# A change to a kernel

A Trainium2 kernel in Tile. Each change is traced through the code before it is run; then its result is given, and at the end why.

## The kernel

This version passes the check below.

~~~python
from contextlib import ExitStack
import numpy as np
import concourse.bass as bass
import concourse.tile as tile
from concourse import mybir
from concourse.masks import make_identity
from concourse._compat import with_exitstack
F32 = mybir.dt.float32
BF16 = mybir.dt.bfloat16
I32 = mybir.dt.int32
AF = mybir.ActivationFunctionType
ALU = mybir.AluOpType
AX = mybir.AxisListType
P = 128
BLK = 16
QW = 512
EPS = 1e-5
EXPO = 0x7F800000
LEAD = 2
NE, NM, NX = 2, 3, 2
PITCH_FF = 50000.0
PITCH_FF_LAST = 29000.0
PITCH_QK = 36000.0
PITCH_W = 20000.0
MARGIN = 600.0
CALLS = (1, 0, 0, 2)
class Pace:
    def __init__(self):
        self.now = 0.0
        self.free = {"v": 0.0, "s": 0.0, "g": 0.0}
    def on(self, engine, ns, ready=0.0):
        t = max(self.free[engine], self.now, ready) + ns
        self.free[engine] = t
        return t
    def v(self, n, ready=0.0):
        return self.on("v", n / 0.96 + 66.0, ready)
    def s(self, n, ready=0.0):
        return self.on("s", n / 1.2 + 90.0, ready)
    def g(self, n, ready=0.0):
        return self.on("g", 2.11 * n + 145.0, ready)
class Side:
    def __init__(self, pace):
        self.pace = pace
        self.streams = []
    def add(self, gen, first=False):
        self.streams.insert(0 if first else len(self.streams), [gen, 0.0, first])
    def step(self, e):
        got = next(e[0], True)
        self.streams.remove(e)
        if got is not True:
            e[1] = got + MARGIN if got else 0.0
            self.streams.insert(0 if e[2] else len(self.streams), e)
    def call(self, n):
        for e in list(self.streams):
            if e[1] <= self.pace.now and (e[2] or n > 0):
                n -= not e[2]
                self.step(e)
    def drain(self, until=lambda: False):
        while self.streams and not until():
            e = min(self.streams, key=lambda e: e[1])
            self.pace.now = max(self.pace.now, e[1]) + 100.0
            self.step(e)
class Banks:
    def __init__(self, pace, make, n):
        self.pace, self.make = pace, make
        self.free = [0.0] * n
        self.k = 0
    def want(self):
        while self.free[self.k % len(self.free)] > self.pace.now:
            yield min(self.free[self.k % len(self.free)], self.pace.now + 2000.0)
    def take(self):
        k = self.k % len(self.free)
        self.k += 1
        self.free[k] = float("inf")
        def done(t):
            self.free[k] = t + MARGIN
        return self.make(), done
@with_exitstack
def tile_attn_fp4ffn_postln(
    ctx: ExitStack,
    tc: tile.TileContext,
    x: bass.AP,
    xT: bass.AP,
    sinT: bass.AP,
    cosT: bass.AP,
    w_qk: bass.AP,
    w_v: bass.AP,
    b_qk: bass.AP,
    b_v: bass.AP,
    w_proj: bass.AP,
    b_proj: bass.AP,
    w_gate: bass.AP,
    w_up: bass.AP,
    w_down: bass.AP,
    out: bass.AP,
):
    nc = tc.nc
    B, N, C = x.shape
    DH, NR = sinT.shape
    FF = w_gate.shape[0]
    HD = DH // 2
    H = C // DH
    NG = 2
    HG = H // NG
    NT = N // P
    NQ = N // QW
    TQ = QW // P
    CC = C // P
    PRE = N - NR
    RB = PRE // QW
    FC = -(-FF // P)
    FH = FF // 2
    WR = 88
    NWR = FF // WR
    SCALE = 1.0 / float(np.sqrt(DH))
    KR = 6 * DH
    KS = KR + 3
    DV = DH + 1
    NQP, NKP, NKL = 3, 3, 9
    assert DH == BLK and HG * DH == P and NQ == 4 and FF % WR == 0 and FH <= QW
    PS = bass.MemoryType.PSUM
    pace = Pace()
    side = Side(pace)
    const = ctx.enter_context(tc.tile_pool(name="const", bufs=1))
    dram = ctx.enter_context(tc.tile_pool(name="dram", bufs=2, space=bass.MemoryType.DRAM))
    ps_e = ctx.enter_context(tc.tile_pool(name="ps_e", bufs=NE, space=PS))
    ps_m = ctx.enter_context(tc.tile_pool(name="ps_m", bufs=NM, space=PS))
    ps_o = ctx.enter_context(tc.tile_pool(name="ps_o", bufs=1, space=PS))
    ps_x = ctx.enter_context(tc.tile_pool(name="ps_x", bufs=NX, space=PS))
    banks = Banks(pace, lambda: ps_x.tile([P, QW], F32, tag="bank", name="bank"), NX)
    def mm(out, lhsT, rhs, start, stop):
        nc.tensor.matmul(out, lhsT=lhsT, rhs=rhs, start=start, stop=stop)
        n = int(np.prod(rhs.shape[1:]))
        pace.now += n / 2.4 + 2.5 if rhs.dtype == BF16 else n / 0.6 + 10.0
    def flip(out, in_, idn):
        nc.tensor.transpose(out, in_, idn)
        pace.now += 60.0 if in_.dtype == BF16 else 110.0
    wp = const.tile([P, CC, C], F32, name="wp")
    bp = const.tile([P, C], F32, name="bp")
    wgu = const.tile([P, 2, CC, FF], F32, name="wgu")
    wd = const.tile([P, FC, C], F32, name="wd")
    ident = const.tile([P, P], F32, name="ident")
    identb = const.tile([P, P], BF16, name="identb")
    nhalf = const.tile([P, 1], F32, name="nhalf")
    bvc = const.tile([P, CC], F32, name="bvc")
    qps = [const.tile([KS, N], BF16, name=f"qp{i}") for i in range(NQP)]
    kps = [const.tile([KS, N], BF16, name=f"kp{i}") for i in range(NKP)]
    vps = [const.tile([P, NT, H, DV], F32, name=f"vp{i}") for i in range(2)]
    po = ps_o.tile([P, QW], F32, name="po")
    wk = ctx.enter_context(tc.tile_pool(name="wk", bufs=2))
    pp = ctx.enter_context(tc.tile_pool(name="pp", bufs=8))
    op = ctx.enter_context(tc.tile_pool(name="op", bufs=2))
    rp = ctx.enter_context(tc.tile_pool(name="rp", bufs=2))
    fw = ctx.enter_context(tc.tile_pool(name="fw", bufs=2))
    early = ExitStack()
    ec = early.enter_context(tc.tile_pool(name="ec", bufs=1))
    ew = early.enter_context(tc.tile_pool(name="ew", bufs=2))
    T0 = RB * QW
    wqk = ec.tile([P, CC, 2, NG, P], F32, name="wqk")
    bqk = ec.tile([P, 2, NG], F32, name="bqk")
    wv = ec.tile([P, CC, C], F32, name="wv")
    cos_sb = ec.tile([P, N - T0], F32, name="cos_sb")
    sin_sb = ec.tile([P, N - T0], F32, name="sin_sb")
    def load_xT(b, blk):
        t = ew.tile([P, CC, QW], F32, tag="xt", name="xt")
        nc.sync.dma_start(
            out=t, in_=xT[b, :, blk * QW : (blk + 1) * QW].rearrange("(c p) n -> p c n", p=P)
        )
        return t
    first_xT = load_xT(0, 0)
    nc.scalar.dma_start(out=wqk, in_=w_qk.rearrange("(c p) s g m -> p c s g m", p=P))
    nc.scalar.dma_start(out=bqk, in_=b_qk)
    if PRE > T0:
        nc.gpsimd.memset(cos_sb[:, : PRE - T0], 1.0)
        nc.gpsimd.memset(sin_sb[:, : PRE - T0], 0.0)
    for src, dst in ((cosT, cos_sb), (sinT, sin_sb)):
        for half in range(2):
            nc.scalar.dma_start(
                out=dst[half * P // 2 : (half + 1) * P // 2, PRE - T0 :],
                in_=src[half * HD : (half + 1) * HD, :]
                .rearrange("(u d) n -> u d n", u=1)
                .broadcast_to([HG, HD, NR]),
            )
    nc.vector.tensor_scalar(sin_sb[: P // 2], sin_sb[: P // 2], -1.0, None, ALU.mult)
    nc.scalar.dma_start(out=wv, in_=w_v.rearrange("(c p) f -> p c f", p=P))
    nc.scalar.dma_start(out=wp, in_=w_proj.rearrange("(c p) f -> p c f", p=P))
    nc.scalar.dma_start(out=bp, in_=b_proj.partition_broadcast(P))
    nc.scalar.dma_start(out=bvc, in_=b_v.rearrange("(c p) -> p c", p=P))
    make_identity(nc, ident)
    nc.gpsimd.tensor_copy(identb, ident)
    nc.gpsimd.memset(nhalf, -0.5)
    for t in kps:
        nc.gpsimd.memset(t[KR:KS, :], 1.0)
    for t in vps:
        nc.gpsimd.memset(t[:, :, :, DH], 1.0)
    nc.vector.memset(po, 0.0)
    def quantize(src, y, rows, nb, eng=None):
        n = nb * BLK
        tt = nc.vector if eng else nc.gpsimd
        cost = pace.v if eng else pace.g
        def blocks(t):
            return t.rearrange("p (n k) -> p n k", k=BLK)
        def wide(t):
            return t[:rows].rearrange("p (n u) -> p n u", u=1).broadcast_to([rows, nb, BLK])
        sc = fw.tile([P, FF // BLK], F32, tag="sc", name="sc")[:, :nb]
        inv = fw.tile([P, FF // BLK], F32, tag="inv", name="inv")[:, :nb]
        m = fw.tile([P, FF], F32, tag="qm", name="qm")[:rows, :n]
        nc.vector.tensor_reduce(sc[:rows], blocks(src), AX.X, ALU.max, apply_absolute_value=True)
        pace.v(n)
        yield
        nc.vector.tensor_scalar(sc[:rows], sc[:rows], 1.0 / 6.0, 1e-12, ALU.mult, ALU.max)
        nc.vector.reciprocal(inv[:rows], sc[:rows])
        nc.vector.tensor_scalar(inv[:rows], inv[:rows], 1.0 - 2.0**-22, None, ALU.mult)
        t = pace.v(3 * 100)
        tt.tensor_tensor(blocks(y), blocks(src), wide(inv), ALU.mult)
        yield cost(n, t)
        nc.vector.tensor_scalar(m.bitcast(I32), y.bitcast(I32), EXPO, None, ALU.bitwise_and)
        nc.vector.tensor_scalar(m, m, 1.0, 1.5 * 2.0**22, ALU.max, ALU.mult)
        t = pace.v(n)
        tt.tensor_tensor(y, y, m, ALU.add)
        cost(n, t)
        if eng:
            yield
        tt.tensor_tensor(y, y, m, ALU.subtract)
        cost(n)
        tt.tensor_tensor(blocks(y), blocks(y), wide(sc), ALU.mult)
        yield cost(n)
    def prepare_weights():
        for m, w in enumerate((w_gate, w_up)):
            for r in range(NWR):
                start = pace.now
                nat = fw.tile([P, C], F32, tag="xr", name="wn")
                nc.sync.dma_start(out=nat[:WR], in_=w[r * WR : (r + 1) * WR, :])
                nq = fw.tile([P, FF], F32, tag="qy", name="wq")[:, :C]
                yield pace.now + 3000.0
                yield from quantize(nat[:WR], nq[:WR], WR, C // BLK)
                yield from banks.want()
                pt, done = banks.take()
                for c in range(CC):
                    flip(pt[:, c * WR : (c + 1) * WR], nq[:WR, c * P : (c + 1) * P], ident[:WR, :WR])
                nc.scalar.copy(
                    wgu[:, m, :, r * WR : (r + 1) * WR],
                    pt[:, : CC * WR].rearrange("p (c r) -> p c r", c=CC),
                )
                done(pace.s(CC * WR))
                yield start + PITCH_W
        for c in range(CC):
            nat = fw.tile([P, FF], F32, tag="h", name="wdn")
            nc.sync.dma_start(out=nat, in_=w_down[c * P : (c + 1) * P, :])
            nq = fw.tile([P, FF], F32, tag="qy", name="wdq")
            yield pace.now + 3000.0
            yield from quantize(nat, nq, P, FF // BLK)
            for f in range(FC):
                k = min(P, FF - f * P)
                yield from banks.want()
                pt, done = banks.take()
                flip(pt[:k, :P], nq[:, f * P : f * P + k], ident)
                nc.scalar.copy(wd[:k, f, c * P : (c + 1) * P], pt[:k, :P])
                done(pace.s(P))
                yield
        yield from banks.want()
        pt, done = banks.take()
        bvw = fw.tile([P, CC, P], F32, tag="c", name="bvw")
        nc.vector.tensor_copy(
            bvw, bvc.rearrange("p (c u) -> p c u", u=1).broadcast_to([P, CC, P])
        )
        for c in range(CC):
            mm(pt[:, :C], bvw[:, c, :], wp[:, c, :], c == 0, c == CC - 1)
        nc.vector.tensor_tensor(bp, pt[:, :C], bp, ALU.add)
        done(pace.v(C))
    scratch = {}
    ready = set()
    def project_qk(b, blk, g, s, xt, fast):
        tt = nc.vector if fast else nc.gpsimd
        cost = pace.v if fast else pace.g
        yield from banks.want()
        pt, done = banks.take()
        for c in range(CC):
            mm(pt, wqk[:, c, s, g, :], xt[:, c, :], c == 0, c == CC - 1)
            if c == 0:
                yield
        q = ew.tile([P, QW], F32, tag="q", name="q")
        nc.scalar.activation(q, pt, AF.Identity, bias=bqk[:, s, g : g + 1])
        t = pace.s(QW)
        done(t)
        if blk >= RB:
            cols = slice(blk * QW - T0, (blk + 1) * QW - T0)
            rot = ew.tile([P, QW], F32, tag="rot", name="rot")
            hp = P // 2
            nc.sync.dma_start(out=rot[:hp], in_=q[hp:])
            nc.sync.dma_start(out=rot[hp:], in_=q[:hp])
            yield t + 3000.0
            tt.tensor_tensor(rot, rot, sin_sb[:, cols], ALU.mult)
            cost(QW)
            tt.tensor_tensor(q, q, cos_sb[:, cols], ALU.mult)
            cost(QW)
            tt.tensor_tensor(q, q, rot, ALU.add)
            t = cost(QW)
        yield t
        part = [ew.tile([P, QW], BF16, tag=f"part{i}", name=f"part{i}") for i in range(3)]
        nc.scalar.copy(part[0], q)
        yield pace.s(QW)
        tt.tensor_tensor(q, q, part[0], ALU.subtract)
        yield cost(QW)
        nc.vector.tensor_copy(part[1], q)
        t = pace.v(QW // 2)
        tt.tensor_tensor(part[2], q, part[1], ALU.subtract)
        yield cost(QW, t)
        for i in range(3):
            for half in range(2):
                nc.sync.dma_start(
                    out=scratch[b, s][
                        i, g * HG : (g + 1) * HG, half * HD : (half + 1) * HD, blk * QW : (blk + 1) * QW
                    ],
                    in_=part[i][half * P // 2 : (half + 1) * P // 2],
                )
    def project_v(b, t, xt):
        yield from banks.want()
        pt, done = banks.take()
        for c in range(CC):
            mm(pt[:, :C], xt[:, c, t % TQ * P : (t % TQ + 1) * P], wv[:, c, :], c == 0, c == CC - 1)
        nc.scalar.copy(
            vps[b % 2][:, t, :, 0:DH], pt[:, :C].rearrange("p (h d) -> p h d", h=H)
        )
        done(pace.s(C))
        yield
    def start_batch(b):
        for s in range(2):
            scratch[b, s] = dram.tile([3, H, DH, N], BF16, tag=f"sc{s}", name=f"scratch{s}")
    def prepare(b, groups, fast=False):
        start = pace.now
        n = 0
        for g in groups:
            for blk in range(NQ):
                xt = first_xT if (b, g, blk) == (0, 0, 0) else load_xT(b, blk)
                if not fast:
                    yield start + n * PITCH_QK
                    yield pace.now + 4000.0
                for s in range(2):
                    if not fast:
                        yield start + n * PITCH_QK
                    n += 1
                    yield from project_qk(b, blk, g, s, xt, fast)
                    if g == 0 and not fast:
                        for t in range(2):
                            yield from project_v(b, blk * TQ + 2 * s + t, xt)
            ready.add((b, g))
    def prepare_v(b):
        for blk in range(NQ):
            xt = load_xT(b, blk)
            yield pace.now + 4000.0
            for t in range(TQ):
                yield from project_v(b, blk * TQ + t, xt)
    items = []
    for b in range(B):
        if b < B - 1 or B == 1:
            items += [(b, tuple((h, c) for c in range(NQ))) for h in range(H)]
        else:
            items += [
                (b, tuple((h0 + j, c) for j in range(NQ)))
                for c in range(NQ)
                for h0 in range(0, H, NQ)
            ]
    kfree = list(kps)
    rows = {}
    def load_item(i):
        b, chunks = items[i]
        qp = qps[i % NQP]
        ks = {}
        def fetch(t, s, h, cols, dst):
            sc = scratch[b, s]
            w = dst.stop - dst.start
            if s == 0:
                parts = [(0, 3, 0), (3, 2, 1), (5, 1, 2)]
            for r, k, p in parts if s == 0 else [(0, 3, None), (3, 2, None), (5, 1, None)]:
                src = sc[0:k, h, :, cols] if p is None else sc[p : p + 1, h, :, cols]
                if p is not None and k > 1:
                    src = src.broadcast_to([k, DH, w])
                nc.sync.dma_start(out=t[r * DH : (r + k) * DH, dst], in_=src)
        if chunks[0][0] == chunks[1][0]:
            fetch(qp, 0, chunks[0][0], slice(0, N), slice(0, N))
        else:
            for j, (h, c) in enumerate(chunks):
                cols = slice(c * QW, (c + 1) * QW)
                fetch(qp, 0, h, cols, slice(j * QW, (j + 1) * QW))
        for h, c in chunks:
            if h not in ks:
                ks[h] = kfree.pop(0)
                fetch(ks[h], 1, h, slice(0, N), slice(0, N))
        rows[i] = qp, [ks[h] for h, c in chunks]
    def release_item(i):
        qp, ks = rows.pop(i)
        for t in ks:
            if not any(t is u for u in kfree):
                kfree.append(t)
    def shift(qp, mx):
        neg = wk.tile([P, NT], F32, tag="neg", name="neg")
        sp = wk.tile([P, 3, NT], BF16, tag="sp", name="sp")
        nc.vector.tensor_reduce(neg, mx, AX.X, ALU.max, negate=True)
        nc.vector.tensor_copy(sp[:, 0, :], neg)
        nc.vector.tensor_tensor(neg, neg, sp[:, 0, :], ALU.subtract)
        nc.vector.tensor_copy(sp[:, 1, :], neg)
        nc.vector.tensor_tensor(sp[:, 2, :], neg, sp[:, 1, :], ALU.subtract)
        yield pace.v(300)
        yield from banks.want()
        pt, done = banks.take()
        pb = pt.bitcast(BF16)[: 3 * NT, :P]
        flip(pb, sp.rearrange("p r t -> p (r t)"), identb)
        st = wk.tile([3 * NT, P], BF16, tag="st", name="st")
        nc.scalar.copy(st, pb)
        done(pace.s(P))
        nc.sync.dma_start(out=qp[KR:KS, :].rearrange("r (t p) -> r t p", p=P), in_=st)
    def maxima():
        for i in range(len(items)):
            qp, ks = rows[i]
            mx = wk.tile([P, NT, NQ], F32, tag="mx", name="mx")
            for t in range(NT):
                for kc in range(NQ):
                    pm = ps_m.tile([P, QW], F32, tag="pm", name="pm")
                    mm(
                        pm,
                        qp[:KR, t * P : (t + 1) * P],
                        ks[t // TQ][:KR, kc * QW : (kc + 1) * QW],
                        True,
                        True,
                    )
                    nc.vector.tensor_reduce(mx[:, t, kc : kc + 1], pm, AX.X, ALU.max)
                    pace.v(QW)
                    if t == NT - 1 and kc == NQ - 1:
                        side.add(shift(qp, mx), first=True)
                    yield
    o_sb = {}
    def normalize(y, dst, key):
        st = fw.tile([P, nc.vector.BN_STATS_DIM], F32, tag=f"st{key}", name="st")
        mv = fw.tile([P, nc.vector.BN_AGGR_DIM], F32, tag=f"mv{key}", name="mv")
        rs = fw.tile([P, 1], F32, tag=f"rs{key}", name="rs")
        nc.vector.bn_stats(st, y)
        nc.vector.bn_aggr(mv, st)
        t = pace.v(C + 80)
        nc.gpsimd.tensor_scalar(rs, mv[:, 1:2], EPS, None, ALU.add)
        nc.gpsimd.tensor_tensor(rs, rs, nhalf, ALU.pow)
        pace.g(0, t)
        yield pace.g(0)
        nc.vector.tensor_scalar(dst, y, mv[:, 0:1], rs, ALU.subtract, ALU.mult)
        pace.v(C)
    def feed_forward(b, t, fast=None):
        o = o_sb[b]
        xr = fw.tile([P, C], F32, tag="xr", name="xr")
        nc.sync.dma_start(out=xr, in_=x[b, t * P : (t + 1) * P, :])
        yield from banks.want()
        pt, done = banks.take()
        for c in range(CC):
            flip(pt[:, c * P : (c + 1) * P], o[:, t, c * P : (c + 1) * P], ident)
        oT = fw.tile([P, CC, P], F32, tag="c", name="oT")
        nc.scalar.copy(oT.rearrange("p c f -> p (c f)"), pt[:, : CC * P])
        done(pace.s(C))
        yield pace.now + 2500.0
        nc.gpsimd.tensor_tensor(xr, xr, bp, ALU.add)
        yield pace.g(C)
        yield from banks.want()
        pt, done = banks.take()
        for c in range(CC):
            mm(pt[:, :C], oT[:, c, :], wp[:, c, :], c == 0, c == CC - 1)
        x2 = fw.tile([P, C], F32, tag="x2", name="x2")
        nc.vector.tensor_tensor(x2, pt[:, :C], xr, ALU.add)
        done(pace.v(C))
        yield
        yield from normalize(x2, x2, "a")
        yield
        dq = fw.tile([P, FF], F32, tag="qy", name="dq")[:, :C]
        yield from quantize(x2, dq, P, C // BLK, fast)
        yield from banks.want()
        pt, done = banks.take()
        for c in range(CC):
            flip(pt[:, c * P : (c + 1) * P], dq[:, c * P : (c + 1) * P], ident)
        xqT = fw.tile([P, CC, P], F32, tag="c", name="xqT")
        nc.scalar.copy(xqT.rearrange("p c f -> p (c f)"), pt[:, : CC * P])
        tx = pace.s(C)
        done(tx)
        yield tx
        h = fw.tile([P, FF], F32, tag="h", name="h")
        for half in range(2):
            cols = slice(half * FH, (half + 1) * FH)
            yield from banks.want()
            pg, done = banks.take()
            for c in range(CC):
                mm(pg[:, :FH], xqT[:, c, :], wgu[:, 0, c, cols], c == 0, c == CC - 1)
                if c == 0:
                    yield
            th = fw.tile([P, FH], F32, tag="th", name="th")
            nc.scalar.activation(th, pg[:, :FH], AF.Tanh, scale=0.5)
            yield pace.s(FH)
            nc.vector.scalar_tensor_tensor(th, th, 1.0, pg[:, :FH], ALU.add, ALU.mult)
            done(pace.v(FH))
            yield
            yield from banks.want()
            pu, done = banks.take()
            for c in range(CC):
                mm(pu[:, :FH], xqT[:, c, :], wgu[:, 1, c, cols], c == 0, c == CC - 1)
                if c == 0:
                    yield
            nc.vector.scalar_tensor_tensor(h[:, cols], pu[:, :FH], 0.5, th, ALU.mult, ALU.mult)
            th_done = pace.v(FH)
            done(th_done)
            yield
        hq = fw.tile([P, FF], F32, tag="qy", name="hq")
        yield from quantize(h, hq, P, FF // BLK, fast)
        hqT = fw.tile([P, FC, P], F32, tag="hqT", name="hqT")
        for f0 in range(0, FC, TQ):
            yield from banks.want()
            pt, done = banks.take()
            full = 0
            for f in range(f0, min(f0 + TQ, FC)):
                k = min(P, FF - f * P)
                cols = slice((f - f0) * P, (f - f0 + 1) * P)
                flip(pt[:k, cols], hq[:, f * P : f * P + k], ident)
                full += k == P
            nc.scalar.copy(
                hqT[:, f0 : f0 + full, :].rearrange("p f t -> p (f t)"), pt[:, : full * P]
            )
            tx = pace.s(full * P)
            if k < P:
                nc.scalar.copy(hqT[:k, f, :], pt[:k, cols])
                tx = pace.s(P)
            done(tx)
            yield
        yield tx
        yield from banks.want()
        pt, done = banks.take()
        for f in range(FC):
            k = min(P, FF - f * P)
            mm(pt[:, :C], hqT[:k, f, :], wd[:k, f, :], f == 0, f == FC - 1)
            if f == FC // 2 - 1:
                yield
        y = fw.tile([P, C], F32, tag="c", name="y")
        nc.vector.tensor_tensor(y, pt[:, :C], x2, ALU.add)
        done(pace.v(C))
        yield
        yield from normalize(y, y, "b")
        nc.sync.dma_start(out=out[b, t * P : (t + 1) * P, :], in_=y)
    ffq = []
    def feed_forwards():
        while True:
            while not ffq:
                yield pace.now + 500.0
            at, b, t = ffq.pop(0)
            if at is None:
                return
            yield at
            yield from feed_forward(b, t)
    def weigh(i, kt, prs):
        b, chunks = items[i]
        for j, (h, c) in enumerate(chunks):
            nc.tensor.matmul(
                po[32 * j : 32 * j + DV, :],
                lhsT=vps[b % 2][:, kt, h, :],
                rhs=prs[j],
                start=(kt == 0),
                stop=(kt == NT - 1),
            )
        pace.now += 1000.0
        if kt == NT - 1:
            raw = rp.tile([P, QW], F32, tag="raw", name="raw")
            nc.scalar.copy(raw, po)
            side.add(divide(i, raw, pace.s(QW)), first=True)
    def divide(i, raw, t):
        b, chunks = items[i]
        if b not in o_sb:
            o_sb[b] = op.tile([P, NT, C], F32, tag="o", name="o_sb")
        o = o_sb[b]
        yield t
        yield from banks.want()
        pt, done = banks.take()
        for t in range(TQ):
            flip(pt[:, t * P : (t + 1) * P], raw[:, t * P : (t + 1) * P], ident)
        yield
        h, c = chunks[0]
        rs = rp.tile([P, TQ, NQ, 1], F32, tag="rs", name="rs")
        if chunks[1][0] == h:
            order = "p (t j d) -> p j t d"
            dst = o[:, :, h * DH : (h + 1) * DH].rearrange("p (j t) d -> p j t d", j=NQ)
        else:
            order = "p (t j d) -> p t j d"
            dst = o[:, c * TQ : (c + 1) * TQ, h * DH : (h + NQ) * DH].rearrange(
                "p t (j d) -> p t j d", j=NQ
            )
        got = pt.rearrange(order, t=TQ, j=NQ)
        nc.vector.reciprocal(rs, got[:, :, :, DH : DH + 1])
        nc.vector.tensor_tensor(
            dst, got[:, :, :, 0:DH], rs.broadcast_to([P, TQ, NQ, DH]), ALU.mult
        )
        done(pace.v(400))
        if i == len(items) - 1:
            return
        pitch = PITCH_FF if b + 2 < B else PITCH_FF_LAST
        due = max(pace.now, ffq[-1][0] + pitch if ffq else 0.0)
        if b == B - 1 and B > 1:
            tiles = range(c * TQ, (c + 1) * TQ) if h == H - NQ else ()
        else:
            tiles = range(NT) if h == H - 1 else ()
        for k, u in enumerate(tiles):
            ffq.append((due + k * pitch, b, u))
    def chain(gens):
        for gen in gens:
            yield from gen
    def run(*gens):
        live = [[gen, 0.0] for gen in gens]
        while live:
            e = min(live, key=lambda e: e[1])
            pace.now = max(pace.now, e[1])
            got = next(e[0], True)
            if got is True:
                live.remove(e)
            else:
                e[1] = got + MARGIN if got else pace.now
    mxs = maxima()
    def need(i):
        if i >= len(items):
            return
        b, chunks = items[i]
        g = max(h for h, c in chunks) // HG
        if (b, g) not in ready:
            print("draining for", i)
            side.drain(lambda: (b, g) in ready)
        if b == B - 1 and B > 1 and len(kfree) < NQ:
            for gg in range(NG):
                if (b, gg) not in ready:
                    print("draining for", i, gg)
                    side.drain(lambda: (b, gg) in ready)
            early.close()
            late = ctx.enter_context(tc.tile_pool(name="late", bufs=1))
            for k in range(NKL):
                t = late.tile([KS, N], BF16, name=f"kl{k}")
                nc.gpsimd.memset(t[KR:KS, :], 1.0)
                kfree.append(t)
        load_item(i)
    start_batch(0)
    run(prepare(0, [0], True))
    need(0)
    side.add(prepare_v(0))
    for k in range(NT * NQ):
        next(mxs)
        pace.now += 400.0
        side.call(1)
    need(1)
    for _ in range(LEAD * NQ):
        next(mxs, None)
        pace.now += 400.0
        side.call(1)
    side.add(feed_forwards())
    side.add(feed_forwards())
    pending = None
    for i in range(len(items)):
        b, chunks = items[i]
        qp, ks = rows[i]
        if i % H == 0:
            gens = [prepare(0, [1])] if b == 0 else []
            if b + 1 < B:
                start_batch(b + 1)
                gens.append(prepare(b + 1, range(NG)))
            side.add(chain(gens))
            if b == 0:
                side.add(prepare_weights())
        for kt in range(NT):
            if kt == 1:
                need(i + 2)
            prs = []
            for j in range(NQ):
                sc = ps_e.tile([P, QW], F32, tag="sc", name="sc")
                mm(sc, ks[j][:, kt * P : (kt + 1) * P], qp[:, j * QW : (j + 1) * QW], True, True)
                pr = pp.tile([P, QW], F32, tag="pr", name="pr")
                nc.scalar.activation(pr, sc, AF.Exp, scale=SCALE)
                pace.s(QW)
                prs.append(pr)
                next(mxs, None)
                if j == 1 and pending is not None:
                    weigh(*pending)
                side.call(CALLS[j])
            pending = (i, kt, prs)
        release_item(i)
    weigh(*pending)
    ffq.append((None, 0, 0))
    ffq.append((None, 0, 0))
    side.drain()
    last = range(NT) if B == 1 else range(NT - TQ, NT)
    run(*(chain(feed_forward(B - 1, t, (t & 1) == 0) for t in last[u::2]) for u in range(2)))
def kernel(**inputs):
    import concourse.bacc as _bacc
    from concourse.bass_utils import run_bass_kernel_spmd as _run
    a = {k[len("L0_attn_") if k.startswith("L0_attn_") else len("L0_ffn_") :]: np.asarray(v)
         for k, v in inputs.items()}
    C = a["x"].shape[-1]
    DH = a["sin"].shape[-1]
    HD = DH // 2
    H = C // DH
    w_qk = a["w_qkv"][:, : 2 * C].reshape(C, 2, 2, H // 2, 2, HD).transpose(0, 1, 2, 4, 3, 5)
    b_qk = a["b_qkv"][: 2 * C].reshape(2, 2, H // 2, 2, HD).transpose(3, 2, 4, 0, 1)
    ins = {
        "x": a["x"],
        "xT": a["x"].transpose(0, 2, 1),
        "sinT": a["sin"].T,
        "cosT": a["cos"].T,
        "w_qk": w_qk.reshape(C, 2, 2, C // 2),
        "w_v": a["w_qkv"][:, 2 * C :],
        "b_qk": b_qk.reshape(C // 2, 2, 2),
        "b_v": a["b_qkv"][2 * C :],
        "w_proj": a["w_proj"],
        "b_proj": a["b_proj"],
        "w_gate": a["w_gate"],
        "w_up": a["w_up"],
        "w_down": a["w_down"],
    }
    nc = _bacc.Bacc("TRN2", target_bir_lowering=False, num_devices=1)
    arrays, args = {}, []
    for name, v in ins.items():
        v = np.ascontiguousarray(v)
        arrays[f"in_{name}_dram"] = v
        args.append(
            nc.dram_tensor(
                f"in_{name}_dram", v.shape, mybir.dt.from_np(v.dtype), kind="ExternalInput"
            ).ap()
        )
    args.append(nc.dram_tensor("out_0_dram", a["x"].shape, F32, kind="ExternalOutput").ap())
    with tile.TileContext(nc) as tc:
        tile_attn_fp4ffn_postln(tc, *args)
    r = _run(nc, [arrays], core_ids=[0])
    return r.results[0]["out_0_dram"]
~~~

## The check

Each version is built for the chip and then run in the instruction-level simulator with its race detector on. The run must end, and the outputs must be finite and agree with the reference within bounds. A version can fail by a data race, a semaphore race, a deadlock, NaN or inf, wrong values, a read of memory that it has not written, or a refusal by the build. The simulator fills memory that was never written with NaN and refuses most reads of bytes that still belong to an earlier tile. Tile gives a tile its slot at its first write; tiles of one tag take their slots in the order in which the code first writes them, while other ready work may be reordered; a deadlock over slots is found when the kernel is built. The race detector takes semaphore waits and drains, with what follows from them, as order. Queue order serves between TensorE's matmuls and transposes, except in the row-tile case below; on another engine it does not order a compute instruction's write after an earlier compute instruction's read, whatever the distance. It also counts as data races, when nothing orders them, two engines on one PSUM bank and 32-partition quadrant, reads included; two matmuls from different row tiles of one tiling mode into one bank and quadrant; and two Pool instructions in which different Q7 cores both read or both write the same 16 partitions, the cores being counted from each operand's start partition. A wait on an engine's compute instruction covers its earlier compute instructions. Most reads of SBUF or PSUM bytes last written under another tensor's name are refused, padding included.

## Change 1, to the kernel above

~~~diff
--- before.py
+++ after.py
@@ -151,7 +151,7 @@
     pp = ctx.enter_context(tc.tile_pool(name="pp", bufs=8))
     op = ctx.enter_context(tc.tile_pool(name="op", bufs=2))
     rp = ctx.enter_context(tc.tile_pool(name="rp", bufs=2))
-    fw = ctx.enter_context(tc.tile_pool(name="fw", bufs=2))
+    fw = ctx.enter_context(tc.tile_pool(name="fw", bufs=1))
     early = ExitStack()
     ec = early.enter_context(tc.tile_pool(name="ec", bufs=1))
     ew = early.enter_context(tc.tile_pool(name="ew", bufs=2))
@@ -194,7 +194,7 @@
     for t in vps:
         nc.gpsimd.memset(t[:, :, :, DH], 1.0)
     nc.vector.memset(po, 0.0)
-    def quantize(src, y, rows, nb, eng=None):
+    def quantize(u, src, y, rows, nb, eng=None):
         n = nb * BLK
         tt = nc.vector if eng else nc.gpsimd
         cost = pace.v if eng else pace.g
@@ -202,9 +202,9 @@
             return t.rearrange("p (n k) -> p n k", k=BLK)
         def wide(t):
             return t[:rows].rearrange("p (n u) -> p n u", u=1).broadcast_to([rows, nb, BLK])
-        sc = fw.tile([P, FF // BLK], F32, tag="sc", name="sc")[:, :nb]
-        inv = fw.tile([P, FF // BLK], F32, tag="inv", name="inv")[:, :nb]
-        m = fw.tile([P, FF], F32, tag="qm", name="qm")[:rows, :n]
+        sc = fw.tile([P, FF // BLK], F32, tag=f"sc{u}", name="sc")[:, :nb]
+        inv = fw.tile([P, FF // BLK], F32, tag=f"inv{u}", name="inv")[:, :nb]
+        m = fw.tile([P, FF], F32, tag=f"qm{u}", name="qm")[:rows, :n]
         nc.vector.tensor_reduce(sc[:rows], blocks(src), AX.X, ALU.max, apply_absolute_value=True)
         pace.v(n)
         yield
@@ -226,14 +226,15 @@
         tt.tensor_tensor(blocks(y), blocks(y), wide(sc), ALU.mult)
         yield cost(n)
     def prepare_weights():
+        u = 0
         for m, w in enumerate((w_gate, w_up)):
             for r in range(NWR):
                 start = pace.now
-                nat = fw.tile([P, C], F32, tag="xr", name="wn")
+                nat = fw.tile([P, C], F32, tag=f"xr{u}", name="wn")
                 nc.sync.dma_start(out=nat[:WR], in_=w[r * WR : (r + 1) * WR, :])
-                nq = fw.tile([P, FF], F32, tag="qy", name="wq")[:, :C]
+                nq = fw.tile([P, FF], F32, tag=f"qy{u}", name="wq")[:, :C]
                 yield pace.now + 3000.0
-                yield from quantize(nat[:WR], nq[:WR], WR, C // BLK)
+                yield from quantize(u, nat[:WR], nq[:WR], WR, C // BLK)
                 yield from banks.want()
                 pt, done = banks.take()
                 for c in range(CC):
@@ -245,11 +246,11 @@
                 done(pace.s(CC * WR))
                 yield start + PITCH_W
         for c in range(CC):
-            nat = fw.tile([P, FF], F32, tag="h", name="wdn")
+            nat = fw.tile([P, FF], F32, tag=f"h{u}", name="wdn")
             nc.sync.dma_start(out=nat, in_=w_down[c * P : (c + 1) * P, :])
-            nq = fw.tile([P, FF], F32, tag="qy", name="wdq")
+            nq = fw.tile([P, FF], F32, tag=f"qy{u}", name="wdq")
             yield pace.now + 3000.0
-            yield from quantize(nat, nq, P, FF // BLK)
+            yield from quantize(u, nat, nq, P, FF // BLK)
             for f in range(FC):
                 k = min(P, FF - f * P)
                 yield from banks.want()
@@ -260,7 +261,7 @@
                 yield
         yield from banks.want()
         pt, done = banks.take()
-        bvw = fw.tile([P, CC, P], F32, tag="c", name="bvw")
+        bvw = fw.tile([P, CC, P], F32, tag=f"c{u}", name="bvw")
         nc.vector.tensor_copy(
             bvw, bvc.rearrange("p (c u) -> p c u", u=1).broadcast_to([P, CC, P])
         )
@@ -430,10 +431,10 @@
                         side.add(shift(qp, mx), first=True)
                     yield
     o_sb = {}
-    def normalize(y, dst, key):
-        st = fw.tile([P, nc.vector.BN_STATS_DIM], F32, tag=f"st{key}", name="st")
-        mv = fw.tile([P, nc.vector.BN_AGGR_DIM], F32, tag=f"mv{key}", name="mv")
-        rs = fw.tile([P, 1], F32, tag=f"rs{key}", name="rs")
+    def normalize(u, y, dst):
+        st = fw.tile([P, nc.vector.BN_STATS_DIM], F32, tag=f"st{u}", name="st")
+        mv = fw.tile([P, nc.vector.BN_AGGR_DIM], F32, tag=f"mv{u}", name="mv")
+        rs = fw.tile([P, 1], F32, tag=f"rs{u}", name="rs")
         nc.vector.bn_stats(st, y)
         nc.vector.bn_aggr(mv, st)
         t = pace.v(C + 80)
@@ -443,15 +444,15 @@
         yield pace.g(0)
         nc.vector.tensor_scalar(dst, y, mv[:, 0:1], rs, ALU.subtract, ALU.mult)
         pace.v(C)
-    def feed_forward(b, t, fast=None):
+    def feed_forward(u, b, t, fast=None):
         o = o_sb[b]
-        xr = fw.tile([P, C], F32, tag="xr", name="xr")
+        xr = fw.tile([P, C], F32, tag=f"xr{u}", name="xr")
         nc.sync.dma_start(out=xr, in_=x[b, t * P : (t + 1) * P, :])
         yield from banks.want()
         pt, done = banks.take()
         for c in range(CC):
             flip(pt[:, c * P : (c + 1) * P], o[:, t, c * P : (c + 1) * P], ident)
-        oT = fw.tile([P, CC, P], F32, tag="c", name="oT")
+        oT = fw.tile([P, CC, P], F32, tag=f"c{u}", name="oT")
         nc.scalar.copy(oT.rearrange("p c f -> p (c f)"), pt[:, : CC * P])
         done(pace.s(C))
         yield pace.now + 2500.0
@@ -461,24 +462,24 @@
         pt, done = banks.take()
         for c in range(CC):
             mm(pt[:, :C], oT[:, c, :], wp[:, c, :], c == 0, c == CC - 1)
-        x2 = fw.tile([P, C], F32, tag="x2", name="x2")
+        x2 = fw.tile([P, C], F32, tag=f"x2{u}", name="x2")
         nc.vector.tensor_tensor(x2, pt[:, :C], xr, ALU.add)
         done(pace.v(C))
         yield
-        yield from normalize(x2, x2, "a")
+        yield from normalize(u, x2, x2)
         yield
-        dq = fw.tile([P, FF], F32, tag="qy", name="dq")[:, :C]
-        yield from quantize(x2, dq, P, C // BLK, fast)
+        dq = fw.tile([P, FF], F32, tag=f"qy{u}", name="dq")[:, :C]
+        yield from quantize(u, x2, dq, P, C // BLK, fast)
         yield from banks.want()
         pt, done = banks.take()
         for c in range(CC):
             flip(pt[:, c * P : (c + 1) * P], dq[:, c * P : (c + 1) * P], ident)
-        xqT = fw.tile([P, CC, P], F32, tag="c", name="xqT")
+        xqT = fw.tile([P, CC, P], F32, tag=f"c{u}", name="xqT")
         nc.scalar.copy(xqT.rearrange("p c f -> p (c f)"), pt[:, : CC * P])
         tx = pace.s(C)
         done(tx)
         yield tx
-        h = fw.tile([P, FF], F32, tag="h", name="h")
+        h = fw.tile([P, FF], F32, tag=f"h{u}", name="h")
         for half in range(2):
             cols = slice(half * FH, (half + 1) * FH)
             yield from banks.want()
@@ -487,7 +488,7 @@
                 mm(pg[:, :FH], xqT[:, c, :], wgu[:, 0, c, cols], c == 0, c == CC - 1)
                 if c == 0:
                     yield
-            th = fw.tile([P, FH], F32, tag="th", name="th")
+            th = fw.tile([P, FH], F32, tag=f"th{u}", name="th")
             nc.scalar.activation(th, pg[:, :FH], AF.Tanh, scale=0.5)
             yield pace.s(FH)
             nc.vector.scalar_tensor_tensor(th, th, 1.0, pg[:, :FH], ALU.add, ALU.mult)
@@ -503,9 +504,9 @@
             th_done = pace.v(FH)
             done(th_done)
             yield
-        hq = fw.tile([P, FF], F32, tag="qy", name="hq")
-        yield from quantize(h, hq, P, FF // BLK, fast)
-        hqT = fw.tile([P, FC, P], F32, tag="hqT", name="hqT")
+        hq = fw.tile([P, FF], F32, tag=f"qy{u}", name="hq")
+        yield from quantize(u, h, hq, P, FF // BLK, fast)
+        hqT = fw.tile([P, FC, P], F32, tag=f"hqT{u}", name="hqT")
         for f0 in range(0, FC, TQ):
             yield from banks.want()
             pt, done = banks.take()
@@ -532,14 +533,14 @@
             mm(pt[:, :C], hqT[:k, f, :], wd[:k, f, :], f == 0, f == FC - 1)
             if f == FC // 2 - 1:
                 yield
-        y = fw.tile([P, C], F32, tag="c", name="y")
+        y = fw.tile([P, C], F32, tag=f"c{u}", name="y")
         nc.vector.tensor_tensor(y, pt[:, :C], x2, ALU.add)
         done(pace.v(C))
         yield
-        yield from normalize(y, y, "b")
+        yield from normalize(u, y, y)
         nc.sync.dma_start(out=out[b, t * P : (t + 1) * P, :], in_=y)
     ffq = []
-    def feed_forwards():
+    def feed_forwards(u):
         while True:
             while not ffq:
                 yield pace.now + 500.0
@@ -547,7 +548,7 @@
             if at is None:
                 return
             yield at
-            yield from feed_forward(b, t)
+            yield from feed_forward(u, b, t)
     def weigh(i, kt, prs):
         b, chunks = items[i]
         for j, (h, c) in enumerate(chunks):
@@ -647,8 +648,8 @@
         next(mxs, None)
         pace.now += 400.0
         side.call(1)
-    side.add(feed_forwards())
-    side.add(feed_forwards())
+    side.add(feed_forwards(0))
+    side.add(feed_forwards(1))
     pending = None
     for i in range(len(items)):
         b, chunks = items[i]
@@ -683,7 +684,7 @@
     ffq.append((None, 0, 0))
     side.drain()
     last = range(NT) if B == 1 else range(NT - TQ, NT)
-    run(*(chain(feed_forward(B - 1, t, (t & 1) == 0) for t in last[u::2]) for u in range(2)))
+    run(*(chain(feed_forward(u, B - 1, t, (t & 1) == 0) for t in last[u::2]) for u in range(2)))
 def kernel(**inputs):
     import concourse.bacc as _bacc
     from concourse.bass_utils import run_bass_kernel_spmd as _run
~~~

### Trace

1. Hunks in diff order.
- `fw` goes from `bufs=2` to `bufs=1`.
- `quantize` gains `u`; its tags become `sc{u}`, `inv{u}`, `qm{u}`.
- `prepare_weights` sets `u = 0`; `wn`, `wq`, `wdn`, `wdq`, `bvw` use `xr0`, `qy0`, `h0`, `qy0`, `c0`.
- `normalize(u, y, dst)` uses `st{u}`, `mv{u}`, `rs{u}` and no longer separates "a" from "b".
- `feed_forward(u, b, t, fast)` uses `xr`, `c`, `x2`, `qy`, `h`, `th`, `hqT`, each with `{u}`.
- `feed_forwards(u)` is added to `side` with 0 and with 1.
- The last line passes `u` from a nested generator expression.
PSUM banks, semaphores, shapes and engines are not altered.

2. Space. Each old tag had two slots. Now there are two tags of one slot, of the same widest shape. The old `sta` and `stb` families had four slots and now have two. The pool does not grow, so no sum is needed.

3. Tag collisions. The names for u=0 are `sc0, inv0, qm0, xr0, qy0, h0, c0, st0, mv0, rs0, x20, th0, hqT0`. All differ. The `rs` and `sc` tags elsewhere belong to pools `rp` and `ps_e`. Closed.

4. One stream alone, with one slot per tag. Tag `c`: `oT` is last read by the `wp` matmuls, before `xqT` is written. `xqT` is last read by the second half's up matmuls, before `y`. `y` is last read by the output DMA, and the next trip's `oT` waits for it. Tag `qy`: `dq` is last read by its flips before `hq` is written. `qm`, `sc` and `inv` are dead at the end of each `quantize`. `st` of the first `normalize` is last read by its `bn_aggr`, `mv` and `rs` by its closing `tensor_scalar`, and the second call comes after that. `x2` is held until `nc.vector.tensor_tensor(y, pt[:, :C], x2, ALU.add)`, and nothing before that asks for a second `x2`. One stream by itself cannot block.

5. Does `prepare_weights` on u=0 cross with `feed_forwards(0)`? The pacing classes take no tag as input, so the order of emitted code is the old one. In that order every `feed_forward` reads `wgu`, `wd` and the folded `bp`, which `prepare_weights` writes. A feed-forward emitted whole before that would have read unwritten weights, so weight preparation likely ends first in code. Its tiles on `xr0`, `qy0`, `h0`, `c0` all have their last readers emitted by then. Closed by `bvw`'s matmuls and the `bp` add at the end of the generator.

6. The two main streams. `side.add(feed_forwards(0))` and `side.add(feed_forwards(1))` bind `u` as a function argument at the call. Their tags are disjoint, so each is the single stream of step 4. `ffq` is shared, but it hands over only `at, b, t`. Closed.

7. Name checks. In `wide`, `u=1` is a keyword of `rearrange` and does not touch the parameter. In `divide`, `for k, u in enumerate(tiles)` is local. `quantize` calls all pass five or six arguments in the new order, and `normalize(u, x2, x2)` and `normalize(u, y, y)` match.

8. The last line: `run(*(chain(feed_forward(u, B - 1, t, (t & 1) == 0) for t in last[u::2]) for u in range(2)))`. Which `u` does each `feed_forward` get? The inner expression's outermost iterable, `last[u::2]`, is evaluated when the inner generator is made, so the tile lists split properly. With N = 4·512 = 2048 and NT = 16 (from `NQ == 4`), and B > 1, they are 12, 14 and 13, 15. The element expression `feed_forward(u, ...)` is evaluated only when `chain` iterates. `chain` is itself a generator, so it does nothing until `next(e[0], True)` in `run`.

9. The star unpacks the outer generator fully before `run` starts. Its variable `u`, a closure cell, is then 1. So tile 12's call is `feed_forward(1, ...)`, tile 13's is `feed_forward(1, ...)`, and so are 14 and 15. The old line used `u` only in the slice, where the binding is early. Both tail streams therefore use the `...1` tags, with one slot each.

10. Does sharing one slot only serialise? Call tile 12 A (fast, on VectorE) and tile 13 B (its `tt` is GpSimd). `run` always advances the generator with the smaller time, so both go through their first stages nearly together. Code order on `xr1` is A.xr, B.xr: B waits for A's `x2` add, which is harmless. On `c1` it starts A.oT, B.oT: B's copy waits for A's `wp` matmuls, also harmless. On `x21` it is A.x2, B.x2. B.x2's first write needs A.x2 released, and the last reader of A.x2 is A's `y` add near the end of A.

11. Does A need anything that stands behind B's later tiles? HG·DH = 128 with DH = 16 gives C = 256. B's four GpSimd passes in `quantize` cost about 2.11·256 + 145 ≈ 685 ns each by `pace.g`, plus margins of 600. From its `xqT` on, A still has four groups of FP32 matmuls, two tanh passes, a full-width quantize, the flips and the down matmuls before `y`. By the pacing, B's `xqT` is emitted well before A's `y`. Code order on `c1` is then A.oT, B.oT, A.xqT, B.xqT, A.y.

12. The cycle: A.y's first write comes after B.xqT's, because tiles of one tag are first written in code order. B.xqT needs `dq`, which needs B.x2. B.x2 needs the sole `x21` slot, held by A.x2. A.x2 is freed only by the add that writes A.y. The tag `qm1` closes the same kind of loop: B's `m` for `dq` stands between A's two `m` tiles, and A's second one leads to A.y. Reordering ready work cannot help, since none of these instructions becomes ready. If B reached `x2` first, the roles swap. With B == 1 the lists are longer and the first pair does the same.

13. Could the old two slots have hidden this? Yes: with `bufs=2` A.x2 and B.x2 live side by side. Here both tail streams leave the `...0` slots idle.

14. Other faults. Nothing new reads unwritten bytes, no engine or operand changes, and tile releases still order reuse. FF is not printed as a number, but the cycle does not depend on its exact value.

15. Weighing. The main streams are sound. The tail gives both generators u = 1 by late binding, and the `x21`/`c1` cycle is met when the slots are assigned in the build, before any simulation. It does not depend on timing in the simulator. The forecast is a slot deadlock.

Verdict before the run: it deadlocks (chance of passing: 4 in 100).

### Result

The version deadlocked.

~~~text
DeadlockException: Deadlock detected!
Tile xr_43741 (needed by I-43742, InstDMACopy from kernel.py::450) is waiting for a slot of tag 'xr1' of pool 'fw' (bufs=1); all of that tag's slots are held by xr_43556.
Tile x2_43573 (needed by I-43574, InstTensorTensor from kernel.py::466) is waiting for a slot of tag 'x21' of pool 'fw' (bufs=1); all of that tag's slots are held by x2_43568.
If the tiles on a line above must be live at the same time, raise bufs= for their tag or give some of them another tag.
  line 725, in kernel: with tile.TileContext(nc) as tc:
~~~

## Trying a fix

Steps 8 to 12 found this fault: x2_43573, needed by I-43574, waits for the one `x21` slot, held by x2_43568. Tile xr_43741, waiting behind xr_43556 on `xr1`, confirms that the tail uses the `...1` tags. The repair tried here binds `u` per stream, keeping one slot per tag.

~~~diff
--- before.py
+++ after.py
@@ -685,5 +685,8 @@
     side.drain()
     last = range(NT) if B == 1 else range(NT - TQ, NT)
-    run(*(chain(feed_forward(u, B - 1, t, (t & 1) == 0) for t in last[u::2]) for u in range(2)))
+    def tail(u):
+        for t in last[u::2]:
+            yield from feed_forward(u, B - 1, t, (t & 1) == 0)
+    run(tail(0), tail(1))
 def kernel(**inputs):
     import concourse.bacc as _bacc
~~~

Each `tail(u)` holds its own argument, so the streams use disjoint `...0` and `...1` tags. Within one stream every tile's last reader is emitted before the next tile of its tag is first written, so slot waits point backward in code. No tile, slot or byte is added. The remaining risk is a second fault hidden in the main part, such as weight preparation overlapping a feed-forward on the `...0` tags; step 5 speaks against it. Chance of passing: 94 in 100.

The patched version passed the check.

The passing run confirms that early binding of `u` in `tail` removes the deadlock, with the one-slot tags kept. It does not show each edge of the cycle. "confirms that the tail uses the `...1` tags" claims too much for the message alone, since `feed_forwards(1)` uses them too; the pass of a patch to the tail alone bears it out. The patch cures the fault, gives up no part of the change, and was not run on a chip.

## Why change 1 failed

Two rules decide. By Python's late binding, the element of a generator expression reads `u` only on iteration. By the check's text, tiles of one tag are first written in code order. Before the change the tail used `u` only in the slice, which is evaluated early, and each shared tag of `fw` had two slots, so two `x2` tiles could be live together.

On a chip. The build stops while the instructions are being ordered, so no program exists and nothing reaches a chip.

The trace in hindsight. The cause was reached in steps 8, 9 and 12, and the passing run of the patched version bears out the late binding. Neither the message nor the runs show the rest of the cycle on `c1` or `qm1`.

Step 3 is right about the tags named `rs` and `sc`, but it leaves out a name that does match the new ones: `start_batch` uses `tag=f"sc{s}"`, giving `sc0` and `sc1` in pool `dram`. The separate pool keeps this harmless.

Step 5 inferred the end of weight preparation from the original kernel's pass, not from a count. Steps 10 and 11 estimated the interleaving. The trace placed the `xr` wait as harmless for the first pair and did not follow it to the later tile that the message names.

To carry over. When a loop variable newly enters code that runs later, such as the element of a nested generator expression, and selects pool tags, check when that code reads it. Where a tag has fewer slots than the streams that may share it, then check whether two interleaved streams end up sharing a tag whose tile lives across later allocations.
